# A change to a kernel

A Trainium2 kernel in Tile for eight cores. Each change is traced through the code before it is run; then its result is given, and at the end why.

## The inputs

From the reference program:

~~~python
kernel_name = 'mk_seq_postln_d1_jaxref_r8_30e129'
~~~

The reference program's inputs, by name, type and shape, before any split over the cores:

~~~text
L0_attn_x: bfloat16 [16, 512, 128]
L0_attn_w_qkv: bfloat16 [128, 384]
L0_attn_b_qkv: bfloat16 [384]
L0_attn_w_proj: bfloat16 [128, 128]
L0_attn_b_proj: bfloat16 [128]
L0_ffn_attn_nw: bfloat16 [128]
L0_ffn_attn_nb: bfloat16 [128]
L0_ffn_wg: bfloat16 [128, 8]
L0_ffn_inter_w: bfloat16 [8, 128, 512]
L0_ffn_inter_b: bfloat16 [8, 512]
L0_ffn_output_w: bfloat16 [8, 512, 128]
L0_ffn_output_b: bfloat16 [8, 128]
L0_ffn_res_inter_w: bfloat16 [128, 512]
L0_ffn_res_inter_b: bfloat16 [512]
L0_ffn_res_output_w: bfloat16 [512, 128]
L0_ffn_res_output_b: bfloat16 [128]
L0_ffn_res_coef: bfloat16 [128, 2]
~~~

## The kernel

This version passes the check below. Lines that stand in the diff are not repeated here, as marked.

~~~python
# ... lines 1 to 3 stand in the diff
    PhysicalAddress,
    get_dma_mask_from_physical,
    logical_to_physical_core_id,
)
F32 = mybir.dt.float32
BF = mybir.dt.bfloat16
F16 = mybir.dt.float16
I32 = mybir.dt.int32
ALU = mybir.AluOpType
AF = mybir.ActivationFunctionType
AX = mybir.AxisListType
NE = 8
NB = 15
ND = NB - NE
SL = NB * 64
CAP = 1024
ISQ = 128.0 ** -0.5
GROUP = [list(range(8))]
def input_shard_spec():
    return {"L0_attn_x": (("core_a", "core_b", "hbm"), None, None)}
def kernel(tc, ins, outs):
    nc = tc.nc
    V, S, G, PE, SP = nc.vector, nc.scalar, nc.gpsimd, nc.tensor, nc.sync
    out = outs[0]
    x = ins["L0_attn_x"]
    pid = nc.vector.partition_id()
    from contextlib import ExitStack
# ... lines 31 to 50 stand in the diff
        wpj = ct([128, 128], BF, "wpj")
        S.dma_start(out=wpj[:], in_=ins["L0_attn_w_proj"][:, :])
# ... lines 53 to 190 stand in the diff
                        PE.matmul(pa[:, i, 0:129], lhsT=pT[:, k, j * 128:(j + 1) * 128], rhs=v16[:, k],
                                  start=(k == 0), stop=(k == 3))
# ... lines 193 to 229 stand in the diff
            V.tensor_copy(L[:], pl[:])
            L8 = L[:, :, 0:8]
            m8 = wt([128, 4], F32, "m8")
            V.tensor_reduce(m8[:], L8, axis=AX.X, op=ALU.max)
            m8b = m8[:].unsqueeze(2).to_broadcast([128, 4, 8])
            er = erank[:].unsqueeze(1).to_broadcast([128, 4, 8])
            t1 = wt([128, 4, 8], F32, "t1")
            V.tensor_tensor(t1[:], L8, m8b, op=ALU.is_equal)
            V.tensor_tensor(t1[:], t1[:], er, op=ALU.mult)
            ix = wt([128, 4], F32, "ix")
# ... lines 240 to 320 stand in the diff
                    PE.matmul(pr[:, j], lhsT=hr[:, c, j * 128:(j + 1) * 128], rhs=rw2[:, c], start=False, stop=(c == 3))
            t = wt([128, 4, 128], F32, "tmix")
            for j in range(4):
                V.scalar_tensor_tensor(t[:, j], pr[:, j], st["c0"][:, j:j + 1], st["xd"][:, j], op0=ALU.mult, op1=ALU.add)
# ... lines 325 to 368 stand in the diff
                if g == 0:
                    V.tensor_copy(eo[:, 0:4], pe[:])
                else:
                    V.tensor_copy(eo[:, 4:7], pe[:, 0:3])
                    V.tensor_copy(eo[0:64, 7], pe[0:64, 3])
            st["eo"] = eo
        def combine(b, off):
            st = state[b]
            mask, C, eo = st["mask"], st["C"], st["eo"]
            t6 = wt([128, 4, 8], F32, "t6")
            V.tensor_tensor(t6[:], mask[:], off.unsqueeze(1).to_broadcast([128, 4, 8]), op=ALU.mult)
            gl = wt([128, 4], F32, "gl")
            V.tensor_reduce(gl[:], t6[:], axis=AX.X, op=ALU.add)
# ... lines 382 to 388 stand in the diff
            for j in range(4):
                for s in range(8):
                    n = 128 if s < 7 else 64
                    PE.matmul(pm[:, j], lhsT=C[0:n, s, j * 128:(j + 1) * 128], rhs=eo[0:n, s], start=(s == 0), stop=(s == 7))
            for j in range(4):
                V.scalar_tensor_tensor(o[:, j], pm[:, j], cm[:, j:j + 1], st["t"][:, j], op0=ALU.mult, op1=ALU.add)
                V.bn_stats(bst[:, j], o[:, j])
                V.bn_aggr(mv[:, j], bst[:, j])
            vv = wt([128, 4], F32, "vv2")
            V.tensor_scalar(vv[:], mv[:, :, 1], 1e-5, None, op0=ALU.add)
            rr = wt([128, 4], F32, "rr2")
            G.tensor_tensor(rr[:], vv[:], mhalf[:, 0:4], op=ALU.pow)
            o16 = ct([128, 4, 128], BF, f"o16_{b}")
            for j in range(4):
                V.tensor_scalar(o16[:, j], o[:, j], mv[:, j, 0:1], rr[:, j:j + 1], op0=ALU.subtract, op1=ALU.mult)
            st["o16"] = o16
        def send(b, cc):
            o16 = state[b]["o16"][:].rearrange("p j d -> p (j d)")
            for arm in tc.SwitchCoreId([mybir.EngineType.Pool, mybir.EngineType.SP], n=128):
                r = arm.logical % 8
                base = arm.logical - r
                if r == 0:
                    srcs = 0
                    for k in range(1, 8):
                        src = logical_to_physical_core_id(base + k, arm.node_id_4)
                        srcs += get_dma_mask_from_physical(src, int(arm) % 128).bit_count()
                    cc.wait_inc(cc.sems[1 + b], srcs, acquire=[recv[:, :, b]])
                    SP.dma_start(out=out[b].rearrange("(p f) d -> p (f d)", p=128), in_=o16)
                    SP.dma_start(
                        out=out.rearrange("(r b) (p f) d -> b p r (f d)", b=2, p=128)[b][:, 1:8],
                        in_=recv[:, :, b])
                else:
                    dst = logical_to_physical_core_id(base, arm.node_id_4)
                    pa = PhysicalAddress.from_phys(dst, node_id=arm.node_id_4)
# ... lines 423 to 428 stand in the diff
            routing(1)
# ... lines 430 to 435 stand in the diff
            sel = wt([16, 8, NE], F32, "sel")
# ... lines 437 to 443 stand in the diff
            off1 = wt([128, NE], F32, "off1")
            V.tensor_tensor(off1[:], off0[:], state[0]["cnt"][:], op=ALU.add)
            combine(0, off0[:])
            send(0, cc)
            experts(1)
            combine(1, off1[:])
            send(1, cc)
~~~

## The check

Each version is built for the chip and then run in the instruction-level simulator with its race detector on. The run must end, and the outputs must be finite and agree with the reference within bounds. A version can fail by a data race, a semaphore race, a deadlock, NaN or inf, wrong values, a read of memory that it has not written, or a refusal by the build. The simulator fills memory that was never written with NaN and refuses most reads of bytes that still belong to an earlier tile. Tile gives a tile its slot at its first write; tiles of one tag take their slots in the order in which the code first writes them, while other ready work may be reordered; a deadlock over slots is found when the kernel is built.

## Change 1, to the kernel above

~~~diff
--- before.py
+++ after.py
@@ -1,3 +1,4 @@
+import math
 import concourse.tile as tile
 from concourse import bass, mybir
 from concourse.libnrt import (
@@ -31,20 +32,17 @@
     with ExitStack() as es:
         cp = es.enter_context(tc.tile_pool(name="const", bufs=1))
         wp = es.enter_context(tc.tile_pool(name="work", bufs=2))
-        pp = es.enter_context(tc.psum_pool(name="ps", bufs=8))
+        pp = es.enter_context(tc.psum_pool(name="ps", bufs=4))
         def ct(shape, dt, name):
             return cp.tile(shape, dt, name=name)
         def wt(shape, dt, name, bufs=None):
             return wp.tile(shape, dt, name=name)
-        def ps(shape=(128, 512), dt=F32):
-            return pp.tile(list(shape), dt, name="ps")
+        def ps(b, shape=(128, 512), dt=F32):
+            return pp.tile(list(shape), dt, name=f"ps{b}")
         cnt_mine = ct([16, NE], F32, "cnt_mine")
         cnt_all = ct([16, 8, NE], F32, "cnt_all")
         recv = ct([128, 7, 2, 512], BF, "recv")
-        xb = []
-        for b in range(2):
-            t = ct([128, 4, 128], BF, f"xb{b}")
-            xb.append(t)
+        xb = [ct([128, 4, 128], BF, f"xb{b}") for b in range(2)]
         SP.dma_start(out=xb[0][:], in_=x[0].rearrange("(p j) d -> p j d", j=4))
         wqkv = ct([128, 384], BF, "wqkv")
         S.dma_start(out=wqkv[:], in_=ins["L0_attn_w_qkv"][:, :])
@@ -53,138 +51,140 @@
         bcol = ct([128, 3], BF, "bcol")
         SP.dma_start(out=bcol[:], in_=ins["L0_attn_b_qkv"].rearrange("(c p) -> p c", p=128))
         bprow = ct([1, 128], BF, "bprow")
-        SP.dma_start(out=bprow[:], in_=ins["L0_attn_b_proj"].rearrange("(o d) -> o d", o=1))
+        S.dma_start(out=bprow[:], in_=ins["L0_attn_b_proj"].rearrange("(o d) -> o d", o=1))
         SP.dma_start(out=xb[1][:], in_=x[1].rearrange("(p j) d -> p j d", j=4))
         ncol = ct([128, 6], BF, "ncol")
-        G.dma_start(out=ncol[:, 0:1], in_=ins["L0_ffn_attn_nw"].rearrange("(p o) -> p o", o=1))
-        G.dma_start(out=ncol[:, 1:2], in_=ins["L0_ffn_attn_nb"].rearrange("(p o) -> p o", o=1))
-        G.dma_start(out=ncol[:, 2:6], in_=ins["L0_ffn_res_inter_b"].rearrange("(c p) -> p c", p=128))
         wgc = ct([128, 10], BF, "wgc")
-        G.dma_start(out=wgc[:, 0:8], in_=ins["L0_ffn_wg"][:, :])
-        G.dma_start(out=wgc[:, 8:10], in_=ins["L0_ffn_res_coef"][:, :])
-        rw1 = ct([128, 512], BF, "rw1")
-        SP.dma_start(out=rw1[:], in_=ins["L0_ffn_res_inter_w"][:, :])
-        rw2 = ct([128, 4, 128], BF, "rw2")
-        SP.dma_start(out=rw2[:], in_=ins["L0_ffn_res_output_w"].rearrange("(c p) m -> p c m", p=128))
-        rb2 = ct([1, 128], BF, "rb2")
-        SP.dma_start(out=rb2[:], in_=ins["L0_ffn_res_output_b"].rearrange("(o d) -> o d", o=1))
-        w1 = ct([128, NE * 512], BF, "w1")
-        w1v = w1[:].rearrange("m (e i) -> m e i", e=NE)
-        SP.dma_start(out=w1v, in_=ins["L0_ffn_inter_w"].rearrange("e m i -> m e i"))
-        w2 = ct([128, NE * 512], BF, "w2")
-        w2v = w2[:].rearrange("p (e c m) -> p e c m", e=NE, c=4)
+        SP.dma_start(out=wgc[:, 0:8], in_=ins["L0_ffn_wg"][:, :])
+        SP.dma_start(out=wgc[:, 8:10], in_=ins["L0_ffn_res_coef"][:, :])
+        SP.dma_start(out=ncol[:, 0:1], in_=ins["L0_ffn_attn_nw"].rearrange("(p o) -> p o", o=1))
+        SP.dma_start(out=ncol[:, 1:2], in_=ins["L0_ffn_attn_nb"].rearrange("(p o) -> p o", o=1))
+        SP.dma_start(out=ncol[:, 2:6], in_=ins["L0_ffn_res_inter_b"].rearrange("(c p) -> p c", p=128))
+        W = ct([128, NE, 1024], BF, "W")
+        SP.dma_start(out=W[:, :, 0:512], in_=ins["L0_ffn_inter_w"].rearrange("e m i -> m e i"))
         for e in range(NE):
-            SP.dma_start(out=w2v[:, e], in_=ins["L0_ffn_output_w"][e].rearrange("(c p) m -> p c m", p=128))
-        b1 = ct([8, 512], BF, "b1")
-        SP.dma_start(out=b1[:], in_=ins["L0_ffn_inter_b"][:, :])
-        b2 = ct([8, 128], BF, "b2")
-        SP.dma_start(out=b2[:], in_=ins["L0_ffn_output_b"][:, :])
-        ident32 = ct([128, 128], F32, "ident32")
-        G.memset(ident32[:], 0.0)
-        G.affine_select(out=ident32[:], in_=ident32[:], pattern=[[-1, 128]], compare_op=ALU.not_equal,
-                        fill=1.0, base=0, channel_multiplier=1)
-        identbf = ct([128, 128], BF, "identbf")
-        V.tensor_copy(identbf[:], ident32[:])
-        ident16 = ct([128, 128], F16, "ident16")
-        V.tensor_copy(ident16[:], ident32[:])
+            SP.dma_start(out=W[:, e, 512:1024].rearrange("p (c m) -> p c m", c=4),
+                         in_=ins["L0_ffn_output_w"][e].rearrange("(c p) m -> p c m", p=128))
+        Wf = W[:].rearrange("p e i -> p (e i)")
         onesbf = ct([128, 128], BF, "onesbf")
         V.memset(onesbf[:], 1.0)
-        ones16 = ct([128, 128], F16, "ones16")
-        V.memset(ones16[:], 1.0)
+        identbf = ct([128, 128], BF, "identbf")
+        G.affine_select(out=identbf[:], in_=onesbf[:], pattern=[[1, 128]], compare_op=ALU.is_equal,
+                        fill=0.0, base=0, channel_multiplier=-1)
+        ident32 = ct([128, 128], F32, "ident32")
+        V.tensor_copy(ident32[:], identbf[:])
+        ident16 = ct([128, 128], F16, "ident16")
+        V.tensor_copy(ident16[:], identbf[:])
         ones32 = ct([16, 128], F32, "ones32")
         V.memset(ones32[:], 1.0 / 16.0)
+        epsc = ct([128, 3], F32, "epsc")
+        V.memset(epsc[:, 0:1], 1e-5)
+        V.memset(epsc[:, 1:2], 1e-17)
+        V.memset(epsc[:, 2:3], math.log(2.0))
+        ones8 = ct([128, NE], F32, "ones8")
+        V.memset(ones8[:], 1.0)
+        m64 = ct([128, NE], F32, "m64")
+        V.memset(m64[:], -64.0)
+        erank = ct([128, NE], F32, "erank")
+        G.iota(erank[:], pattern=[[-1, NE]], base=NE, channel_multiplier=0, allow_small_or_imprecise_dtypes=True)
         lstrict = ct([128, 128], BF, "lstrict")
         G.affine_select(out=lstrict[:], in_=onesbf[:], pattern=[[1, 128]], compare_op=ALU.is_gt,
                         fill=0.0, base=0, channel_multiplier=-1)
         lincl = ct([128, 128], BF, "lincl")
         G.affine_select(out=lincl[:], in_=onesbf[:], pattern=[[1, 128]], compare_op=ALU.is_ge,
                         fill=0.0, base=0, channel_multiplier=-1)
+        def late_setup():
+            nonlocal iota_s, sidx, kend, e64, pidx, mhalf, rtab, rw1, rw2, rb2, b1, b2
+            G.dma_start(out=rw1[:], in_=ins["L0_ffn_res_inter_w"][:, :])
+            G.dma_start(out=rw2[:], in_=ins["L0_ffn_res_output_w"].rearrange("(c p) m -> p c m", p=128))
+            G.iota(e64[:], pattern=[[64, NE]], base=0, channel_multiplier=0, allow_small_or_imprecise_dtypes=True)
+            G.iota(kend[:], pattern=[[64, ND], [-64, NE]], base=448 - 64, channel_multiplier=0,
+                   allow_small_or_imprecise_dtypes=True)
+            G.iota(pidx[:], pattern=[[0, 1]], base=0, channel_multiplier=1, allow_small_or_imprecise_dtypes=True)
+            G.iota(iota_s[:], pattern=[[1, SL]], base=0, channel_multiplier=0, allow_small_or_imprecise_dtypes=True)
+            G.iota(sidx[:], pattern=[[128, 8]], base=0, channel_multiplier=1, allow_small_or_imprecise_dtypes=True)
+            G.dma_start(out=rb2[:], in_=ins["L0_ffn_res_output_b"].rearrange("(o d) -> o d", o=1))
+            G.dma_start(out=b1[:], in_=ins["L0_ffn_inter_b"][:, :])
+            G.dma_start(out=b2[:], in_=ins["L0_ffn_output_b"][:, :])
+            G.memset(mhalf[:], -0.5)
+            G.memset(rtab[:, 0:8], 1.0)
+            G.memset(rtab[:, 8:16], 0.0)
+        rw1 = ct([128, 512], BF, "rw1")
+        rw2 = ct([128, 4, 128], BF, "rw2")
+        rb2 = ct([1, 128], BF, "rb2")
+        b1 = ct([8, 512], BF, "b1")
+        b2 = ct([8, 128], BF, "b2")
         iota_s = ct([128, SL], F16, "iota_s")
-        G.iota(iota_s[:], pattern=[[1, SL]], base=0, channel_multiplier=0, allow_small_or_imprecise_dtypes=True)
         sidx = ct([128, 8], F32, "sidx")
-        G.iota(sidx[:], pattern=[[128, 8]], base=0, channel_multiplier=1, allow_small_or_imprecise_dtypes=True)
-        k64 = ct([128, ND, NE], F32, "k64")
-        G.iota(k64[:], pattern=[[64, ND], [0, NE]], base=0, channel_multiplier=0, allow_small_or_imprecise_dtypes=True)
+        kend = ct([128, ND, NE], F32, "kend")
         e64 = ct([128, NE], F32, "e64")
-        G.iota(e64[:], pattern=[[64, NE]], base=0, channel_multiplier=0, allow_small_or_imprecise_dtypes=True)
-        p64 = ct([128, NE], F32, "p64")
-        G.iota(p64[:], pattern=[[-64, NE]], base=448, channel_multiplier=0, allow_small_or_imprecise_dtypes=True)
-        erank = ct([128, NE], F32, "erank")
-        G.iota(erank[:], pattern=[[-1, NE]], base=NE, channel_multiplier=0, allow_small_or_imprecise_dtypes=True)
         pidx = ct([8, 1], F32, "pidx")
-        G.iota(pidx[:], pattern=[[0, 1]], base=0, channel_multiplier=1, allow_small_or_imprecise_dtypes=True)
         mhalf = ct([128, 8], F32, "mhalf")
-        G.memset(mhalf[:], -0.5)
         rtab = ct([16, 16], F32, "rtab")
-        G.memset(rtab[:, 0:8], 1.0)
-        G.memset(rtab[:, 8:16], 0.0)
-        ones8 = ct([128, NE], F32, "ones8")
-        V.memset(ones8[:], 1.0)
         ncf = ct([128, 6], F32, "ncf")
-        V.tensor_copy(ncf[:], ncol[:])
         nw, nb = ncf[:, 0:1], ncf[:, 1:2]
         wg32 = ct([128, 10], F32, "wg32")
-        V.tensor_copy(wg32[:], wgc[:])
         bcf = ct([128, 3], F32, "bcf")
-        V.tensor_copy(bcf[:], bcol[:])
+        S.preload_act_table_set("natural_log_exp_and_others")
         wT = ct([128, 3, 128], BF, "wT")
-        p0 = ps((128, 3, 128), BF)
+        p0 = ps(1, (128, 3, 128), BF)
         for i in range(3):
             PE.transpose(p0[:, i], wqkv[:, i * 128:(i + 1) * 128], identbf[:])
         V.tensor_copy(wT[:], p0[:])
-        p1 = ps((128, 512))
+        p1 = ps(1, (128, 512))
         PE.matmul(p1[:, 0:128], lhsT=wT[:, 0], rhs=wT[:, 1], start=True, stop=True)
         PE.matmul(p1[:, 128:256], lhsT=wT[:, 2], rhs=wpj[:], start=True, stop=True)
-        PE.matmul(p1[:, 256:257], lhsT=wT[:, 1], rhs=bcol[:, 0:1], start=True, stop=True)
-        bvb = ct([128, 128], BF, "bvb")
-        V.tensor_scalar(bvb[:], onesbf[:], bcf[:, 2:3], None, op0=ALU.mult)
-        PE.matmul(p1[:, 384:512], lhsT=bvb[:], rhs=wpj[:], start=True, stop=False)
-        PE.matmul(p1[:, 384:512], lhsT=onesbf[0:1, :], rhs=bprow[:], start=False, stop=True)
         mq16 = ct([128, 128], F16, "mq16")
+        wvp16 = ct([128, 128], F16, "wvp16")
+        cb = ct([128, 1], F32, "cb")
+        cvb = ct([128, 128], F32, "cvb")
         V.tensor_copy(mq16[:], p1[:, 0:128])
-        wvp16 = ct([128, 128], F16, "wvp16")
         S.copy(wvp16[:], p1[:, 128:256])
-        cb = ct([128, 1], F32, "cb")
-        V.tensor_copy(cb[:], p1[:, 256:257])
-        cvb = ct([128, 128], F32, "cvb")
-        V.tensor_copy(cvb[:], p1[:, 384:512])
+        p2 = ps(1, (128, 512))
+        PE.matmul(p2[:, 256:257], lhsT=wT[:, 1], rhs=bcol[:, 0:1], start=True, stop=True)
+        V.tensor_copy(cb[:], p2[:, 256:257])
+        PE.matmul(p2[:, 384:512], lhsT=bcol[:, 2:3].to_broadcast([128, 128]), rhs=wpj[:], start=True, stop=False)
+        PE.matmul(p2[:, 384:512], lhsT=onesbf[0:1, :], rhs=bprow[:], start=False, stop=True)
+        V.tensor_copy(cvb[:], p2[:, 384:512])
         state = [dict(), dict()]
         def attention(b):
             st = state[b]
             xT = wt([128, 512], F16, "xT")
-            pt = ps((128, 512), BF)
+            pt = ps(b, (128, 512), BF)
             for j in range(4):
                 PE.transpose(pt[:, j * 128:(j + 1) * 128], xb[b][:, j], identbf[:])
             V.tensor_copy(xT[:], pt[:])
             g16 = wt([128, 512], F16, "g16")
-            pg = ps()
+            pg = ps(b)
             PE.matmul(pg[:], lhsT=mq16[:], rhs=xT[:], start=True, stop=True)
             S.activation(g16[:], pg[:], AF.Identity, bias=cb[:])
+            xcv = wt([128, 4, 128], F32, "xcv")
+            G.tensor_tensor(xcv[:], xb[b][:], cvb[:].unsqueeze(1).to_broadcast([128, 4, 128]), op=ALU.add)
+            nmax = wt([128, 4], BF, "nmax")
+            for q in range(4):
+                pq = ps(b)
+                PE.matmul(pq[:], lhsT=g16[:, q * 128:(q + 1) * 128], rhs=xT[:], start=True, stop=True)
+                V.tensor_reduce(nmax[:, q:q + 1], pq[:], axis=AX.X, op=ALU.max, negate=True)
             v16 = wt([128, 4, 129], F16, "v16")
             V.memset(v16[:, :, 128:129], 1.0)
-            pv = ps((128, 4, 128))
+            pv = ps(b, (128, 4, 128))
             for k in range(4):
                 PE.matmul(pv[:, k], lhsT=xT[:, k * 128:(k + 1) * 128], rhs=wvp16[:], start=True, stop=True)
-            V.tensor_tensor(v16[:, :, 0:128], pv[:], cvb[:].unsqueeze(1).to_broadcast([128, 4, 128]), op=ALU.add)
-            nmax = wt([128, 4], F32, "nmax")
-            dg = wt([128, 4, 128], BF, "dg")
-            for q in range(4):
-                pq = ps()
-                PE.matmul(pq[:], lhsT=g16[:, q * 128:(q + 1) * 128], rhs=xT[:], start=True, stop=True)
-                V.tensor_reduce(nmax[:, q:q + 1], pq[:], axis=AX.X, op=ALU.max, negate=True)
-                V.tensor_scalar(dg[:, q], identbf[:], nmax[:, q:q + 1], None, op0=ALU.mult)
+            S.copy(v16[:, :, 0:128], pv[:])
             pT = wt([128, 4, 512], F16, "pT")
             for k in range(4):
-                pk = ps()
+                pk = ps(b)
                 PE.matmul(pk[:], lhsT=xT[:, k * 128:(k + 1) * 128], rhs=g16[:], start=True, stop=False)
-                PE.matmul(pk[:], lhsT=onesbf[:], rhs=dg[:].rearrange("p j d -> p (j d)"), start=False, stop=True)
+                for q in range(4):
+                    PE.matmul(pk[:, q * 128:(q + 1) * 128], lhsT=nmax[:, q:q + 1].to_broadcast([128, 128]),
+                              rhs=identbf[:], start=False, stop=(q == 3))
                 S.activation(pT[:, k], pk[:], AF.Exp, scale=ISQ)
             y = wt([128, 4, 128], F32, "y")
             rs = wt([128, 4], F32, "rs")
             bst = wt([128, 4, 6], F32, "bst")
             mv = wt([128, 4, 2], F32, "mv")
             for h in range(2):
-                pa = ps((128, 2, 256))
+                pa = ps(b, (128, 2, 256))
                 for i in range(2):
                     j = 2 * h + i
                     for k in range(4):
@@ -193,37 +193,45 @@
                 V.reciprocal(rs[:, 2 * h:2 * h + 2], pa[:, :, 128])
                 for i in range(2):
                     j = 2 * h + i
-                    V.scalar_tensor_tensor(y[:, j], pa[:, i, 0:128], rs[:, j:j + 1], xb[b][:, j],
+                    V.scalar_tensor_tensor(y[:, j], pa[:, i, 0:128], rs[:, j:j + 1], xcv[:, j],
                                            op0=ALU.mult, op1=ALU.add)
                     V.bn_stats(bst[:, j], y[:, j])
                     V.bn_aggr(mv[:, j], bst[:, j])
-            vv = wt([128, 2, 4], F32, "vv")
-            V.tensor_scalar(vv[:, 0], mv[:, :, 1], 1e-5, None, op0=ALU.add)
-            V.tensor_scalar(vv[:, 1], mv[:, :, 1], 1e-17, None, op0=ALU.add)
-            rr = wt([128, 2, 4], F32, "rr")
-            G.tensor_tensor(rr[:], vv[:], mhalf[:].rearrange("p (a j) -> p a j", a=2), op=ALU.pow)
+            if b == 0:
+                V.tensor_copy(ncf[:], ncol[:])
+                V.tensor_copy(wg32[:], wgc[:])
+                late_setup()
+            lv = wt([128, 2, 4], F32, "lv")
+            rr = wt([128, 4], F32, "rr")
             r2 = wt([128, 4], F32, "r2")
-            G.tensor_scalar(r2[:], rr[:, 0], 2.0, None, op0=ALU.mult)
+            S.activation(lv[:, 0], mv[:, :, 1], AF.Ln, bias=epsc[:, 1:2])
+            S.activation(rr[:], lv[:, 0], AF.Exp, scale=-0.5)
+            nmr = wt([128, 4], F32, "nmr")
+            V.scalar_tensor_tensor(nmr[:], mv[:, :, 0], -1.0, rr[:], op0=ALU.mult, op1=ALU.mult)
             z = wt([128, 4, 128], F32, "z")
             z16 = wt([128, 4, 128], BF, "z16")
             xd = wt([128, 4, 128], F32, "x1d")
-            for j in range(4):
-                V.tensor_scalar(z[:, j], y[:, j], mv[:, j, 0:1], rr[:, 1, j:j + 1], op0=ALU.subtract, op1=ALU.mult)
-                G.tensor_scalar(xd[:, j], y[:, j], mv[:, j, 0:1], r2[:, j:j + 1], op0=ALU.subtract, op1=ALU.mult)
+            for j in (0, 1):
+                V.tensor_scalar(z[:, j], y[:, j], mv[:, j, 0:1], rr[:, j:j + 1], op0=ALU.subtract, op1=ALU.mult)
+            for j in (2, 3):
+                S.activation(z[:, j], y[:, j], AF.Identity, bias=nmr[:, j:j + 1], scale=rr[:, j:j + 1])
             G.tensor_copy(z16[:], z[:])
-            pz = ps((128, 4, 128))
+            pz = ps(b, (128, 4, 128))
             for j in range(4):
                 PE.transpose(pz[:, j], z[:, j], ident32[:])
             aT32 = wt([128, 512], F32, "aT32")
             aT16 = wt([128, 512], BF, "aT16")
-            pzf = pz[:].rearrange("p j t -> p (j t)")
-            S.activation(aT32[:], pzf, AF.Identity, bias=nb, scale=nw)
-            V.tensor_scalar(aT16[:], pzf, nw, nb, op0=ALU.mult, op1=ALU.add)
+            S.activation(aT32[:], pz[:].rearrange("p j t -> p (j t)"), AF.Identity, bias=nb, scale=nw)
+            G.tensor_copy(aT16[:], aT32[:])
+            S.activation(lv[:, 1], mv[:, :, 1], AF.Ln, bias=epsc[:, 0:1])
+            S.activation(r2[:], lv[:, 1], AF.Exp, scale=-0.5, bias=epsc[:, 2:3])
+            for j in range(4):
+                G.tensor_scalar(xd[:, j], y[:, j], mv[:, j, 0:1], r2[:, j:j + 1], op0=ALU.subtract, op1=ALU.mult)
             st.update(z16=z16, xd=xd, aT32=aT32, aT16=aT16)
         def routing(b):
             st = state[b]
             aT32 = st["aT32"]
-            pl = ps((128, 4, 10))
+            pl = ps(b, (128, 4, 10))
             for j in range(4):
                 PE.matmul(pl[:, j], lhsT=aT32[:, j * 128:(j + 1) * 128], rhs=wg32[:], start=True, stop=True)
             L = wt([128, 4, 10], F32, "L")
@@ -240,81 +248,90 @@
             V.tensor_reduce(ix[:], t1[:], axis=AX.X, op=ALU.max)
             mask = wt([128, 4, 8], BF, "mask")
             V.tensor_tensor(mask[:], er, ix[:].unsqueeze(2).to_broadcast([128, 4, 8]), op=ALU.is_equal)
-            pc = ps((128, 5, 8))
+            pc = ps(b, (128, 5, 8))
+            for ji in range(4):
+                PE.matmul(pc[:, 4], lhsT=onesbf[:], rhs=mask[:, ji], start=(ji == 0), stop=(ji == 3))
             for jo in range(4):
                 for ji in range(4):
                     PE.matmul(pc[:, jo], lhsT=(lincl if ji < jo else lstrict)[:], rhs=mask[:, ji],
                               start=(ji == 0), stop=(ji == 3))
-            for ji in range(4):
-                PE.matmul(pc[:, 4], lhsT=onesbf[:], rhs=mask[:, ji], start=(ji == 0), stop=(ji == 3))
             loc = pc[:, 0:4]
-            cnt = wt([128, NE], F32, "cnt")
-            V.tensor_copy(cnt[:], pc[:, 4])
+            em = wt([128, 4], F32, "em")
+            V.tensor_scalar(em[:], ix[:], -64.0, 512.0, op0=ALU.mult, op1=ALU.add)
             pad = wt([128, NE], I32, "pad")
-            V.tensor_scalar(pad[:], cnt[:], -1.0, 63.0, op0=ALU.add, op1=ALU.max)
+            V.tensor_scalar(pad[:], pc[:, 4], -1.0, 63.0, op0=ALU.add, op1=ALU.max)
             V.tensor_scalar(pad[:], pad[:], -64, None, op0=ALU.bitwise_and)
-            oend = wt([128, NE], F32, "oend")
-            V.tensor_tensor_scan(oend[:], ones8[:], pad[:], 0.0, op0=ALU.mult, op1=ALU.add)
-            dd = wt([128, NE], F32, "dd")
-            V.tensor_tensor(dd[:], oend[:], pad[:], op=ALU.subtract)
-            V.tensor_tensor(dd[:], dd[:], p64[:], op=ALU.add)
-            bc = lambda t: t[:].unsqueeze(1).to_broadcast([128, 4, 8])
-            t2 = wt([128, 4, 8], F32, "t2")
-            V.scalar_tensor_tensor(t2[:], loc, 64.0, bc(dd), op0=ALU.is_ge, op1=ALU.mult)
-            V.tensor_tensor(t2[:], t2[:], loc, op=ALU.add)
-            V.tensor_tensor(t2[:], t2[:], bc(e64), op=ALU.add)
-            V.tensor_tensor(t2[:], t2[:], mask[:], op=ALU.mult)
-            pos = wt([128, 4], F32, "pos")
-            V.tensor_reduce(pos[:], t2[:], axis=AX.X, op=ALU.add)
+            dd = wt([128, NE + 1], F32, "dd")
+            V.memset(dd[:, 0:1], 448.0)
+            V.tensor_tensor_scan(dd[:, 1:NE + 1], m64[:], pad[:], 448.0, op0=ALU.add, op1=ALU.add)
+            bc = lambda t: t.unsqueeze(1).to_broadcast([128, 4, 8])
             t3 = wt([128, 4, 8], F32, "t3")
             V.tensor_tensor(t3[:], mask[:], loc, op=ALU.mult)
             rank = wt([128, 4], F32, "rank")
             V.tensor_reduce(rank[:], t3[:], axis=AX.X, op=ALU.add)
+            t2 = wt([128, 4, 8], F32, "t2")
+            V.tensor_tensor(t2[:], mask[:], bc(dd[:, 0:NE]), op=ALU.mult)
+            dm = wt([128, 4], F32, "dm")
+            V.tensor_reduce(dm[:], t2[:], axis=AX.X, op=ALU.add)
+            V.tensor_tensor(em[:], em[:], rank[:], op=ALU.add)
+            pos = wt([128, 4], F32, "pos")
+            V.scalar_tensor_tensor(pos[:], rank[:], 64.0, dm[:], op0=ALU.is_ge, op1=ALU.mult)
+            V.tensor_tensor(pos[:], pos[:], em[:], op=ALU.add)
+            pos16 = wt([128, 4], F16, "pos16")
+            V.tensor_copy(pos16[:], pos[:])
             cmp = wt([128, ND, NE], F32, "cmp")
-            V.tensor_tensor(cmp[:], k64[:], oend[:].unsqueeze(1).to_broadcast([128, ND, NE]), op=ALU.is_ge)
+            V.tensor_tensor(cmp[:], kend[:], dd[:, 1:NE + 1].unsqueeze(1).to_broadcast([128, ND, NE]), op=ALU.is_ge)
             ebs = wt([128, ND], F32, "ebs")
             V.tensor_reduce(ebs[:], cmp[:], axis=AX.X, op=ALU.add)
             ebi = wt([1, 8], I32, "ebi")
             V.tensor_scalar(ebi[:, 0:ND], ebs[0:1, :], 7.0, None, op0=ALU.min)
+            wov = wt([128, ND, 1024], BF, "wov")
+            for k in range(ND):
+                reg = SP.value_load(ebi[0:1, k:k + 1], min_val=0, max_val=7)
+                SP.dma_start(out=wov[:, k], in_=Wf[:, bass.ds(reg * 1024, 1024)])
+            P = wt([128, 4, SL], BF, "P")
+            for j in range(4):
+                V.tensor_scalar(P[:, j], iota_s[:], pos[:, j:j + 1], None, op0=ALU.is_equal)
+            pb = ps(b)
+            for j in range(4):
+                PE.matmul(pb[:, j * 128:(j + 1) * 128], lhsT=pos16[:, j:j + 1].to_broadcast([128, 128]),
+                          rhs=ident16[:], start=True, stop=True)
+            posb = wt([128, 512], F16, "posb")
+            S.copy(posb[:], pb[:])
             e1 = wt([8, NB], BF, "e1")
-            V.tensor_copy(e1[:, 0:8], ident32[0:8, 0:8])
+            V.tensor_copy(e1[:, 0:8], identbf[0:8, 0:8])
             V.tensor_scalar(ebs[0:8, :], ebs[0:8, :], 7.0, None, op0=ALU.min)
             V.tensor_scalar(e1[:, 8:NB], ebs[0:8, :], pidx[:], None, op0=ALU.is_equal)
-            P = wt([128, 4, SL], BF, "P")
-            dgp = wt([128, 4, 128], F16, "dgp")
-            for j in range(4):
-                V.tensor_scalar(P[:, j], iota_s[:], pos[:, j:j + 1], None, op0=ALU.is_equal)
-                V.tensor_scalar(dgp[:, j], ident16[:], pos[:, j:j + 1], None, op0=ALU.mult)
-            pb = ps()
-            PE.matmul(pb[:], lhsT=ones16[:], rhs=dgp[:].rearrange("p j d -> p (j d)"), start=True, stop=True)
-            posb = wt([128, 512], F16, "posb")
-            S.copy(posb[:], pb[:])
+            cnt = wt([128, NE], F32, "cnt")
+            V.tensor_copy(cnt[:], pc[:, 4])
+            sub = wt([128, 4, 10], F32, "sub")
+            V.tensor_tensor(sub[:, :, 0:8], L8, m8b, op=ALU.subtract)
+            m2 = wt([128, 4], F32, "m2")
+            V.tensor_tensor(m2[:], L[:, :, 8], L[:, :, 9], op=ALU.max)
+            V.tensor_tensor(sub[:, :, 8:10], L[:, :, 8:10], m2[:].unsqueeze(2).to_broadcast([128, 4, 2]),
+                            op=ALU.subtract)
+            last_exp = S.activation(sub[:], sub[:], AF.Exp)
+            gs = wt([128, 2, 4], F32, "gs")
+            V.tensor_reduce(gs[:, 0], sub[:, :, 0:8], axis=AX.X, op=ALU.add)
+            V.tensor_reduce(gs[:, 1], sub[:, :, 8:10], axis=AX.X, op=ALU.add)
+            V.reciprocal(gs[:], gs[:])
+            c0 = wt([128, 4], F32, "c0")
+            V.tensor_tensor(c0[:], sub[:, :, 8], gs[:, 1], op=ALU.mult)
+            c1 = wt([128, 4], F32, "c1")
+            V.tensor_tensor(c1[:], sub[:, :, 9], gs[:, 1], op=ALU.mult)
+            V.tensor_tensor(c1[:], c1[:], gs[:, 0], op=ALU.mult)
             C = wt([128, 8, 512], BF, "C")
             for s in range(8):
-                V.tensor_scalar(C[:, s], posb[:], sidx[:, s:s + 1], None, op0=ALU.is_equal)
-            sub = wt([128, 4, 8], F32, "sub")
-            V.tensor_tensor(sub[:], L8, m8b, op=ALU.subtract)
-            S.activation(sub[:], sub[:], AF.Exp)
-            gs = wt([128, 4], F32, "gs")
-            V.tensor_reduce(gs[:], sub[:], axis=AX.X, op=ALU.add)
-            V.reciprocal(gs[:], gs[:])
-            cc_ = wt([128, 4], F32, "cc_")
-            V.tensor_tensor(cc_[:], L[:, :, 8], L[:, :, 9], op=ALU.subtract)
-            S.activation(cc_[:], cc_[:], AF.Tanh, scale=0.5)
-            c0 = wt([128, 4], F32, "c0")
-            V.tensor_scalar(c0[:], cc_[:], 0.5, 0.5, op0=ALU.mult, op1=ALU.add)
-            c1 = wt([128, 4], F32, "c1")
-            V.tensor_scalar(c1[:], cc_[:], -0.5, 0.5, op0=ALU.mult, op1=ALU.add)
-            V.tensor_tensor(c1[:], c1[:], gs[:], op=ALU.mult)
-            st.update(mask=mask, cnt=cnt, rank=rank, ebi=ebi, e1=e1, P=P, C=C, c0=c0, c1=c1)
+                (G if s in (3, 7) else V).tensor_scalar(C[:, s], posb[:], sidx[:, s:s + 1], None, op0=ALU.is_equal)
+            st.update(mask=mask, cnt=cnt, rank=rank, wov=wov, e1=e1, P=P, C=C, c0=c0, c1=c1, last_exp=last_exp)
         def resmlp(b):
             st = state[b]
             hr = wt([128, 4, 512], BF, "hr")
             for c in range(4):
-                ph = ps()
+                ph = ps(b)
                 PE.matmul(ph[:], lhsT=rw1[:, c * 128:(c + 1) * 128], rhs=st["aT16"][:], start=True, stop=True)
                 S.activation(hr[:, c], ph[:], AF.Gelu_apprx_tanh, bias=ncf[:, 2 + c:3 + c])
-            pr = ps((128, 4, 128))
+            pr = ps(b, (128, 4, 128))
             for j in range(4):
                 PE.matmul(pr[:, j], lhsT=onesbf[0:1, :], rhs=rb2[:], start=True, stop=False)
                 for c in range(4):
@@ -325,44 +342,39 @@
             st["t"] = t
         def experts(b):
             st = state[b]
-            P, e1, ebi = st["P"], st["e1"], st["ebi"]
+            P, e1, wov = st["P"], st["e1"], st["wov"]
             xdT = wt([128, SL], BF, "xdT")
             for lo, hi in ((0, 512), (512, SL)):
-                px = ps()
+                px = ps(b)
                 for j in range(4):
                     PE.matmul(px[:, 0:hi - lo], lhsT=st["z16"][:, j], rhs=P[:, j, lo:hi], start=(j == 0), stop=(j == 3))
-                V.tensor_scalar(xdT[:, lo:hi], px[:, 0:hi - lo], nw, nb, op0=ALU.mult, op1=ALU.add)
-            regs = [PE.value_load(ebi[0:1, k:k + 1], min_val=0, max_val=7) for k in range(ND)]
+                if lo == 0:
+                    S.activation(xdT[:, lo:hi], px[:, 0:hi - lo], AF.Identity, bias=nb, scale=nw)
+                else:
+                    V.tensor_scalar(xdT[:, lo:hi], px[:, 0:hi - lo], nw, nb, op0=ALU.mult, op1=ALU.add)
             eo = wt([128, 8, 128], BF, "eo")
             for g, (k0, k1) in enumerate(((0, NE), (NE, NB))):
                 n = k1 - k0
+                wsrc = W if g == 0 else wov
                 eb = e1[:, k0:k1].unsqueeze(2).to_broadcast([8, n, 64])
                 hT = wt([128, 4, 512], BF, "hT")
                 for c in range(4):
-                    ph = ps()
+                    ph = ps(b)
                     PE.matmul(ph[:, 0:n * 64].rearrange("p (k s) -> p k s", s=64), lhsT=b1[:, c * 128:(c + 1) * 128],
                               rhs=eb, start=True, stop=False)
                     for i in range(n):
-                        if g == 0:
-                            w = w1[:, i * 512 + c * 128:i * 512 + (c + 1) * 128]
-                        else:
-                            w = w1[:, bass.ds(regs[i] * 512 + c * 128, 128)]
-                        PE.matmul(ph[:, i * 64:(i + 1) * 64], lhsT=w, rhs=xdT[:, (k0 + i) * 64:(k0 + i + 1) * 64],
-                                  start=False, stop=(i == n - 1))
+                        PE.matmul(ph[:, i * 64:(i + 1) * 64], lhsT=wsrc[:, i, c * 128:(c + 1) * 128],
+                                  rhs=xdT[:, (k0 + i) * 64:(k0 + i + 1) * 64], start=False, stop=(i == n - 1))
                     S.activation(hT[:, c, 0:n * 64], ph[:, 0:n * 64], AF.Gelu_apprx_tanh)
-                po = ps()
+                po = ps(b)
                 PE.matmul(po[:, 0:n * 64].rearrange("p (k s) -> p k s", s=64), lhsT=b2[:], rhs=eb, start=True, stop=False)
                 for i in range(n):
                     for c in range(4):
-                        if g == 0:
-                            w = w2[:, i * 512 + c * 128:i * 512 + (c + 1) * 128]
-                        else:
-                            w = w2[:, bass.ds(regs[i] * 512 + c * 128, 128)]
-                        PE.matmul(po[:, i * 64:(i + 1) * 64], lhsT=w, rhs=hT[:, c, i * 64:(i + 1) * 64],
-                                  start=False, stop=(i == n - 1 and c == 3))
+                        PE.matmul(po[:, i * 64:(i + 1) * 64], lhsT=wsrc[:, i, 512 + c * 128:640 + c * 128],
+                                  rhs=hT[:, c, i * 64:(i + 1) * 64], start=False, stop=(i == n - 1 and c == 3))
                 eoT = wt([128, 512], BF, "eoT")
                 S.copy(eoT[:, 0:n * 64], po[:, 0:n * 64])
-                pe = ps((128, 4, 128), BF)
+                pe = ps(b, (128, 4, 128), BF)
                 for s in range(4):
                     w_ = min(128, n * 64 - s * 128)
                     PE.transpose(pe[0:w_, s], eoT[:, s * 128:s * 128 + w_], identbf[:])
@@ -382,7 +394,7 @@
             V.tensor_tensor(gl[:], gl[:], st["rank"][:], op=ALU.add)
             cm = wt([128, 4], F32, "cm")
             V.scalar_tensor_tensor(cm[:], gl[:], float(CAP), st["c1"][:], op0=ALU.is_lt, op1=ALU.mult)
-            pm = ps((128, 4, 128))
+            pm = ps(b, (128, 4, 128))
             o = wt([128, 4, 128], F32, "o")
             bst = wt([128, 4, 6], F32, "bst2")
             mv = wt([128, 4, 2], F32, "mv2")
@@ -423,6 +435,7 @@
                     cc.remote_dma(recv[:, r - 1, b], o16, remote_sem=cc.sems[1 + b], pid=pa.pnc, routing_id=pa.rid,
                                   dma_engine_mask=get_dma_mask_from_physical(int(arm) % 128, dst))
         with tc.collective(replica_groups=GROUP, shared_outs=[cnt_all[:], recv[:]], sems=3) as cc:
+            V.tensor_copy(bcf[:], bcol[:])
             attention(0)
             routing(0)
             attention(1)
@@ -430,6 +443,8 @@
             V.tensor_tensor(cnt_mine[:], state[0]["cnt"][0:16, :], state[1]["cnt"][0:16, :], op=ALU.add)
             inc = cc.remote_dma_broadcast_einops(cnt_all[:], cnt_mine[:], remote_sem=cc.sems[0], repeat="R p f -> S p R f")
             cc.wait_inc(cc.sems[0], inc, acquire=[cnt_all[:]])
+            with tc.issue_after(state[1]["last_exp"].ins):
+                S.preload_act_table_set("gelu_apprx_tanh_and_others")
             resmlp(0)
             experts(0)
             resmlp(1)
@@ -437,7 +452,7 @@
             V.tensor_tensor(sel[:], cnt_all[:], rtab[:, bass.ds(8 - pid, 8)].unsqueeze(2).to_broadcast([16, 8, NE]), op=ALU.mult)
             pre = wt([16, NE], F32, "pre")
             V.tensor_reduce(pre[:], sel[:].rearrange("p r e -> p e r"), axis=AX.X, op=ALU.add)
-            pf = ps((128, NE))
+            pf = ps(0, (128, NE))
             PE.matmul(pf[:], lhsT=ones32[:], rhs=pre[:], start=True, stop=True)
             off0 = wt([128, NE], F32, "off0")
             V.tensor_copy(off0[:], pf[:])
~~~

### Trace

1. Hunks in order.
- `import math` is added.
- The PSUM pool goes from one tag `ps` with 8 slots to tags `ps0` and `ps1` with 4 each.
- `xb` becomes a comprehension.
- DMAs change queue. `w1`/`w2` become one `W` [128, 8, 1024].
- Identities come from `onesbf`. `epsc`, `m64`, `kend` and `late_setup` are new.
- `p1` is split into `p1` and `p2`.
- Attention: bias moves from `v16` to `xcv`, `nmax` is bf16, the diagonals `dg` are gone, and Ln/Exp replace pow.
- Routing: new position arithmetic, `wov` gathered by SP DMAs, and softmax replaces tanh.
- Experts read `W` or `wov`.
- Main body: table preload under `tc.issue_after`, and `pf` in `ps0`.

2. PSUM slots. The widest tile is (128, 512) F32, 2048 bytes, one bank. Two tags times 4 slots is 8 banks, and the partition has 8. Can a batch wait on its own slots?
- Setup takes `p0`, `p1`, `p2` in `ps1`, and each is emptied by copies that need no later PSUM tile.
- Attention(0) takes `pt`, `pg`, four `pq`, `pv`, four `pk`, two `pa`, `pz`. The fifth, `pq` number 2, waits for `pt`, whose only reader writes `xT`. Each later tile likewise has an evacuation that depends on tiles before it.
- In routing, `pc` is held until `V.tensor_copy(cnt[:], pc[:, 4])`, which needs only `pc`.
- `pf` in `ps0` follows experts(0) and precedes `pm`. Its input `pre` comes from the counts, and its copy into `off0` precedes `combine(0, ...)`.

No cycle appears.

3. Python names. `late_setup` declares `nonlocal` over names that `kernel` binds further down, such as `rw1 = ct(...)` and `kend = ct(...)`. The call sits in attention(0), after those bindings. Its writers of `kend`, `iota_s`, `sidx`, `pidx`, `b1`, `rtab` and `mhalf` are therefore traced before routing(0), and so before any reader. `ncf` and `wg32` are copied under `if b == 0:`, ahead of the `aT32` activation and `pl`. `e64`, `ones8` and `bcf` are left with no printed reader, which is harmless.

4. Identity. The predicate value is j − p with `is_equal`, keeping 1 from `onesbf` on the diagonal and 0 elsewhere. `ident32` and `ident16` are exact copies.

5. `p1` and `p2`. The second `start=True` in a bank clears bits, not data, as the Trainium skill's PSUM page states, so `p1[:, 0:128]` survives. `cb` is copied before the 384:512 group, and Tile orders engines on one bank. Row m of `p2[:, 384:512]` is sum_p bv[p]·wpj[p, n] plus `bprow[n]`: the old value with a stride-0 stationary operand. Is step 0 legal there? The Trainium skill gives fast weight load a column step range of −1023 to 1024, which includes 0.

6. Softmax shift. `nmax[:, q:q+1]` broadcast against `identbf` gives out[m, n] = nmax[n], added to columns q·128 to q·128+127. For q = 0, 1, 2 and 3 these are the queries that `pq` reduced over. The full-width first matmul set the bits in all 512 columns, so the four `start=False` pieces add. Only q = 3 has `stop`; that flag has no hardware effect. `dg` already rounded this shift to bf16. Does a bf16 reduce output trip a low-precision check? A maximum selects and does not accumulate, so only the output rounds; the printed lines do not show the builder's rule. This stays a small risk.

7. Bias and layer norm. With c out of `v16`, sum(p·v)/sum(p) + xb + c equals the old y. Column 128 of `v16` is still memset to 1. `rr` = exp(−0.5·ln(var + 1e-17)), and `r2` = exp(−0.5·ln(var + 1e-5) + ln 2), twice the inverse root. `nmr` = −mean·rr, so Identity gives (y − mean)·rr for j = 2, 3. GpSimd reads only SBUF in `xcv`, `z16`, `aT16` and `xd`.

8. Positions. The scan state becomes state − 64 + pad from 448, so dd[0] = 448 and dd[e] = 448 + oend[e−1] − 64e. That is the old oend − pad + p64. `em` starts as −64·(8 − e) + 512 = 64e. Then pos = 64e + rank + (rank ≥ 64)·dd[e], as before. For e = 0, rank 64, the result is 64 + 448 = 512, the first overflow block. `kend` is 384 + 64k − 64e against 384 + oend[e] − 64e, the same test as 64k ≥ oend[e]. Values up to 959 are exact in fp16, so `pos16` and `posb` lose nothing.

9. `pc`. Group 4 now runs first, and the later starts leave its data. V's `pad` read and PE's other groups share a bank, and Tile serializes them. `t3` has one PSUM input only.

10. `wov`. Each trip loads `ebi[0:1, k:k + 1]`, clamped to 7. Offset reg·1024 reaches at most 7168, ending at 8192, the width of `Wf`. k runs 0 to 6 and fills all seven rows. W's nine loading DMAs are traced earlier, so Tile makes the copies wait. In group 1, `wsrc[:, i]` with i from 0 to 6 matches block 8 + i. The halves 0:512 and 512 + c·128 match the loads. Two batches use two slots.

11. Space. Constants are about 46.8 kB. The work pool is near 70.5 kB, doubled to 141 kB, with `wov` 14336 bytes, `C` 8192 and `P` 7680 inside it. The total, about 188 kB, is far below the about 208 KiB usable.

12. Gates. exp(l8 − m)/sum equals the sigmoid of the difference, the old tanh form; `c1` multiplies by 1/sum of the expert exps, as before. `sub` is written in both parts, 0:8 and 8:10, before the Exp. `C` slices 3 and 7 come from GpSimd, disjoint from V's.

13. Preload. `tc.issue_after(state[1]["last_exp"].ins)` adds an edge on ScalarE from the batch 1 Exp, which exists after `routing(1)`. No Exp follows in the code. The Trainium skill puts Exp and Ln together in `natural_log_exp_and_others`. It also says that the back end loads before every activation needing a set, so ordering cannot yield a wrong function. The spelling of the gelu set is not confirmed by the printed lines.

14. Weighing. No race, slot cycle, unwritten read or algebra change was found. The remaining doubts are the builder's view of bf16 `nmax`, GpSimd `is_equal`, and the set name. The riskiest new access is the `wov` gather, closed by `max_val=7` with `bass.ds(reg * 1024, 1024)` inside 8192 columns. The forecast is a pass, with a build refusal as the main alternative.

Verdict before the run: it passes the check (chance of passing: 80 in 100).

### Result

The version passed the check.

## Why change 1 passed

A near version read memory that it had not written, or went out of bounds:

~~~text
concourse.bass_interp.WorkerFailure: Worker process crashed during simulation: 1 (exit code 1), 2 (exit code 1), 3 (exit code 1), 4 (exit code 1), 5 (exit code 1), 6 (exit code 1), 7 (exit code 1), 8 (exit code 1)
Worker 1 raised RuntimeError: Attempt to read data for sbuf tensor ncf_173 (id: 41) accessed memory that's uninitialized
(The other workers' errors are in this exception's `raised`, and on stderr.)
~~~

From that version to this one:

~~~diff
--- before.py
+++ after.py
@@ -198,4 +198,8 @@
                     V.bn_stats(bst[:, j], y[:, j])
                     V.bn_aggr(mv[:, j], bst[:, j])
+            if b == 0:
+                V.tensor_copy(ncf[:], ncol[:])
+                V.tensor_copy(wg32[:], wgc[:])
+                late_setup()
             lv = wt([128, 2, 4], F32, "lv")
             rr = wt([128, 4], F32, "rr")
@@ -434,7 +438,4 @@
             V.tensor_copy(bcf[:], bcol[:])
             attention(0)
-            V.tensor_copy(ncf[:], ncol[:])
-            V.tensor_copy(wg32[:], wgc[:])
-            late_setup()
             routing(0)
             attention(1)
~~~

The place most easily broken is the move of `V.tensor_copy(ncf[:], ncol[:])` out of the setup. `nw` and `nb` are only views, `nw, nb = ncf[:, 0:1], ncf[:, 1:2]`, and their first reader is inside `attention(0)`: `S.activation(aT32[:], pz[:].rearrange("p j t -> p (j t)"), AF.Identity, bias=nb, scale=nw)`. In this version the copy stands under `if b == 0:` after the `h` loop, so it is traced before that activation, and Tile orders read after write.

The near version had the same copy after the `attention(0)` call. The activation was then traced with no earlier writer of `ncf`, so there was nothing to wait for. Its message, "sbuf tensor ncf_173 (id: 41) accessed memory that's uninitialized", names that buffer. It does not print the instruction; the `aT32` activation is the only reader of `ncf` that the near version traces before the copy. That a dependency runs only from an earlier traced write comes from the language; that the read is refused comes from the message.

`wg32` and the tiles that `late_setup()` fills are first read in `routing(0)` or later, so both positions serve them. The rest holds as traced: dd[e] = 448 + oend[e−1] − 64e gives the old positions, and the `wov` copies end at column 8192 of `Wf`.

The trace in hindsight. The forecast was right. Step 3 decided it: it places the `ncf` and `wg32` copies "ahead of the `aT32` activation and `pl`", and for `ncf` that is the very order that the near version lacked. Step 14, however, ranked the `wov` gather as the riskiest access; the near run shows the `ncf` read to be the tight one. Recounted and standing: two tags of 4 one-bank slots make 8 banks; nine DMAs load `W`; 7 · 1024 + 1024 = 8192; about 188 kB against about 208 KiB.

The pass settles step 14's doubts for build and simulator: bf16 `nmax`, GpSimd `is_equal` and the name of the gelu set. Steps 6 and 13 had left the first and last open because the printed lines do not show the builder's rules. No run on a chip is shown.

To carry over. When a setup write is deferred into or past a helper, look for the first read of that tile through its aliases (here `nw` and `nb`) inside the helper, and check that the write is traced before it.
